# A change to a kernel

A Trainium2 kernel in Tile. Each change is traced through the code before it is run; then its result is given, and at the end why.

## The inputs

From the reference program:

~~~python
kernel_name = 'mk_seq_preln_d1_jaxref_r4_6d8ef3'
~~~

The reference program's inputs, by name, type and shape:

~~~text
L0_attn_x: float32 [8, 512, 512]
L0_attn_Wq: float32 [512, 512]
L0_attn_Wk: float32 [128, 512]
L0_attn_Wv: float32 [128, 512]
L0_attn_memory: float32 [128, 128]
L0_attn_memory_norm: float32 [128, 1]
L0_attn_memory_weight: float32 [1]
L0_ffn_router_w: float32 [16, 512]
L0_ffn_e_bias: float32 [16]
L0_ffn_gate_up_proj: float32 [16, 384, 512]
L0_ffn_down_proj: float32 [16, 512, 192]
L0_ffn_shared_gate_w: float32 [192, 512]
L0_ffn_shared_up_w: float32 [192, 512]
L0_ffn_shared_down_w: float32 [512, 192]
~~~

## The kernel

This version passes the check below. Parts that the changes do not touch are left out, as marked.

~~~python
from collections import deque
from contextlib import ExitStack, nullcontext
import concourse.bass as bass
import concourse.tile as tile
from concourse import mybir
from concourse.bass import ds
from concourse._compat import with_exitstack
F32 = mybir.dt.float32
F16 = mybir.dt.float16
BF16 = mybir.dt.bfloat16
I32 = mybir.dt.int32
U32 = mybir.dt.uint32
U16 = mybir.dt.uint16
# ... lines 14 to 16 left out
PSUM = bass.MemoryType.PSUM
DRAM = bass.MemoryType.DRAM
D = 512
S = 512
E = 16
I = 192
WS = 64.0
IWS = 1.0 / WS
SPAN = 64.0
XW = 1024 + 4 * E
SGW = 2 * I + E
GRP = 8
# ... lines 29 to 40 stand in the diff
C_J = C_ESEG + 16
C_LI = C_J + 16
C_SH = C_LI + 16
C_UT = C_SH + 16
C_P = C_UT + 128
C_TOT = C_P + 1
P_BLK = 0
# ... lines 48 to 53 left out
def geometry(nb):
    ntok = nb * S
# ... lines 56 to 59 left out
def body(ctx, tc, x, wqkv, memn, mw, rw, ebias, wgu, wdn, sgu, sdn, cst, pst, tio, out, dbg=None, nb=8):
    nc = tc.nc
    NTOK, SEG, NT = geometry(nb)
    NROW = E * SEG + 128
    con = ctx.enter_context(tc.tile_pool(name="con", bufs=1))
    dr = ctx.enter_context(tc.tile_pool(name="dr", bufs=1, space=DRAM))
# ... lines 66 to 69 left out
    half = con.tile([128, 2], F32, name="half")
    nc.vector.memset(half, 0.5)
    cmx = con.tile([128, 1], F32, name="cmx")
    nc.vector.memset(cmx, 0.0)
    xp_d = dr.tile([NTOK, D], F32, name="xp_d")
    q_d = dr.tile([nb, 4, 512, 512], F16, name="q_d")
    k_d = dr.tile([nb, 512, 512], F16, name="k_d")
    v_d = dr.tile([nb, 128, 4, 2, 128], F32, name="v_d")
    xs_d = dr.tile([NROW, XW], U16, name="xs_d")
# ... lines 79 to 89 stand in the diff
    def layernorm_stats(pool, src, n, tag):
        st = pool.tile([128, n, 6], F32, name=f"st{tag}")
        mv = pool.tile([128, n, 2], F32, name=f"mv{tag}")
        rs = pool.tile([128, n], F32, name=f"rs{tag}")
        for i in range(n):
            nc.vector.bn_stats(st[:, i, :], src[:, i, :])
            nc.vector.bn_aggr(mv[:, i, :], st[:, i, :])
        nc.gpsimd.tensor_scalar(rs, mv[:, :, 1], 1e-5, None, ALU.add)
        nc.gpsimd.tensor_tensor(rs, rs, mhalf[:, 0:n], ALU.pow)
        return mv, rs
    with ExitStack() as c0:
# ... lines 101 to 115 left out
        def normalize(b, t):
# ... lines 117 to 121 left out
            row = a3.tile([128, 1024], F16, name="row", bufs=4)
            nc.vector.tensor_scalar(mv[:, 0, 0:1], mv[:, 0, 0:1], -1.0, None, ALU.mult)
            nc.gpsimd.tensor_scalar(xn, x4[:, t, :], mv[:, 0, 0:1], rs[:, 0:1], ALU.add, ALU.mult)
# ... lines 125 to 130 left out
        with tc.manual_schedule(engines={EN.SP, EN.Activation, EN.DVE, EN.Pool}):
# ... lines 132 to 146 left out
            def first_norm(t, mv, rs):
                xn = a2.tile([128, 512], F32, name="xn", bufs=3)
                row = a3.tile([128, 1024], F16, name="row", bufs=4)
                nc.vector.tensor_scalar(xn, x4[:, t, :], mv[:, 0, 0:1], rs[:, 0:1], ALU.subtract, ALU.mult)
# ... lines 151 to 156 left out
            for t in range(4):
                first_norm(t, *st.pop(t))
                if t < 2:
                    st[t + 2] = first_stats(t + 2)
            for c in range(4):
                nc.vector.scalar_tensor_tensor(wl[:, c, :], wf[c], WS, wh[:, c, :], ALU.mult, ALU.subtract)
            if nb > 1:
# ... lines 164 to 170 left out
        nc.vector.tensor_scalar(wcol, wcol, 1.0, None, ALU.add)
        nc.vector.reciprocal(wcol, wcol)
        vscale = con.tile([128, 1], F32, name="vscale")
        nc.vector.tensor_scalar(vscale, wcol, -IWS, IWS, ALU.mult, ALU.add)
        nc.vector.tensor_scalar(mm[:, 0:128], mm[:, 0:128], wcol, None, ALU.mult)
# ... lines 176 to 183 left out
        for g in range(4):
            q2 = w0.tile([128, 2, 512], F16, name=f"qlp{g}")
            nc.vector.tensor_scalar(q2[:, 1, :], zero, pc[:, P_COL + 4 + g : P_COL + 5 + g], None, ALU.add)
            qlp.append(q2)
        blk = w0.tile([128, 64], BF16, name="blk")
        nc.vector.tensor_copy(blk, pc[:, P_BQ : P_BQ + 64])
        def project(ps, xT, f0):
            terms = [(wh, c, k) for c in range(4) for k in (c, 4 + c)] + [(wl, c, c) for c in range(4)]
            for n, (w, c, k) in enumerate(terms):
                nc.tensor.matmul(ps, w[:, c, f0 : f0 + 128], xT[:, k, :], start=n == 0, stop=n == 11)
        def memory_part(b, g, sg, more=0):
            x4 = x4s[b]
            me = a2.tile([128, 4, 128], F32, name="me")
            for u in range(2):
# ... lines 198 to 206 left out
                nc.vector.tensor_tensor(
                    me[:, 2 * u : 2 * u + 2, :], am[:, :, 0:128], rd.unsqueeze(2).to_broadcast([128, 2, 128]), ALU.mult
                )
            xc = x4[:, :, g * 128 : (g + 1) * 128]
            nc.gpsimd.tensor_tensor(xc, xc, me, ALU.add)
            if g == 3:
                nc.gpsimd.dma_start(xp_d[b * S : (b + 1) * S, :].rearrange("(t p) d -> p t d", p=128), x4)
        held, after = deque(), deque()
        for b in range(nb):
# ... lines 216 to 223 left out
            nc.vector.tensor_scalar(kb, kb, kb, 1.0 / (S * S), ALU.mult, ALU.mult)
            nc.vector.scalar_tensor_tensor(kl, kp, IWS, kh, ALU.mult, ALU.subtract)
            sqk = a2.tile([128, 512], BF16, name="sqk")
            nc.scalar.activation(sqk, kp, AF.Square, scale=IWS)
            nc.scalar.dma_start(kv[:, 0:4:2, :], kh.unsqueeze(1).to_broadcast([128, 2, 512]))
            nc.sync.dma_start(kv[:, 1, :], kl)
            sqs = []
            for g in range(4):
                qp = pp.tile([128, 512], F32, name="pj")
                project(qp, xT, g * 128)
                if after:
                    after.popleft()()
# ... lines 236 to 238 left out
                nc.vector.scalar_tensor_tensor(ql[:, 0, :], qp, IWS, qh, ALU.mult, ALU.subtract)
                sq = a2.tile([128, 512], BF16, name="sq", bufs=5)
                nc.scalar.activation(sq, qp, AF.Square, scale=IWS)
                sqs.append(sq)
                if g == 0 and b + 2 < nb:
                    late = load_x(b + 2, 4)
                if b + 1 < nb:
                    normalize(b + 1, g)
                qv = q_d[b, g].rearrange("(f t) n -> f t n", t=4)
                nc.scalar.dma_start(qv[:, 0:2, :], qh.unsqueeze(1).to_broadcast([128, 2, 512]))
# ... lines 249 to 255 left out
                nc.vector.scalar_tensor_tensor(ex, ex, 1.0, th, ALU.add, ALU.mult)
                nc.vector.scalar_tensor_tensor(ex, ex, 2.0, th, ALU.add, ALU.mult)
                nc.vector.scalar_tensor_tensor(sg, qp, IWS, ex, ALU.mult, ALU.max)
                held.append((b, g, sg))
                if len(held) > 3:
                    memory_part(*held.popleft())
# ... lines 262 to 284 left out
            def bound(b=b, nx=nx, kb=kb, kv=kv):
# ... lines 286 to 291 left out
                nc.vector.tensor_scalar(qc[:, 0:2], qk[:, 1:3], qc[:, 2:3], None, ALU.mult)
                nc.gpsimd.tensor_tensor(qc[:, 0:2], qc[:, 0:2], half, ALU.pow)
                nc.vector.tensor_tensor(qc[:, 2:3], qc[:, 0:1], qc[:, 1:2], ALU.add)
                nc.vector.tensor_tensor(cmx, cmx, qc[:, 2:3], ALU.max)
                nc.vector.tensor_scalar(
                    qc[:, 3:4], qc[:, 0:1], pc[:, P_COL + 3 : P_COL + 4], pc[:, P_COL + 1 : P_COL + 2], ALU.mult, ALU.add
                )
                kc = kst[b % 2]
                nc.scalar.activation(
                    kc[:].rearrange("p (a n) -> p a n", a=4),
                    ones16.unsqueeze(1).to_broadcast([128, 4, 128]),
                    AF.Copy,
                    scale=qc[:, 3:4],
                )
                nc.sync.dma_start(kv[:, 3, :], kc)
            after.append(bound)
# ... lines 308 to 314 stand in the diff
            fl = con.tile([1, 2], F32, name="fl")
            fli = con.tile([1, 1], I32, name="fli")
            nc.vector.reduce_max(fl[:, 0:1], cp, AX.X)
            nc.vector.tensor_scalar(fl[:, 1:2], fl[:, 0:1], 0.25 * 1.02, SPAN, ALU.mult, ALU.is_le)
            nc.vector.tensor_copy(fli, fl[:, 1:2])
        with tc.issue_after(turned.ins):
            for more in range(1, len(held) + 1):
                memory_part(*held.popleft(), more)
    tight = nc.values_load(fli[0:1, 0:1], min_val=0, max_val=1, skip_runtime_bounds_check_because="it is a comparison")
    with tc.If(tight < 1):
        with ExitStack() as cg:
            gp = cg.enter_context(tc.tile_pool(name="gp", bufs=2))
            gs = cg.enter_context(tc.tile_pool(name="gs", bufs=4, space=PSUM))
            gt = cg.enter_context(tc.tile_pool(name="gt", bufs=2, space=PSUM))
            for b in range(nb):
                kt = gp.tile([128, 4, 512], F16, name="gk")
                nc.sync.dma_start(kt, k_d[b].rearrange("(j p) n -> p j n", p=128))
                for g in range(4):
                    qt = gp.tile([128, 4, 512], F16, name="gq")
                    nc.sync.dma_start(qt, q_d[b, g].rearrange("(j p) n -> p j n", p=128))
                    mt = gt.tile([8, 512], F32, name="mt")
                    for t in range(4):
                        mx = gp.tile([128, 8], F32, name="mx")
                        for h in range(8):
                            j, r = h // 2, 64 * (h % 2)
                            sp = gs.tile([128, 512], F32, name="sp")
                            nc.tensor.matmul(
                                sp, qt[r : r + 64, j, t * 128 : (t + 1) * 128], kt[r : r + 64, j, :], start=True, stop=True
                            )
                            nc.vector.reduce_max(mx[:, h : h + 1], sp, AX.X)
                        nc.tensor.transpose(mt[:, t * 128 : (t + 1) * 128], mx, ident)
                    m2 = gp.tile([8, 2, 512], F16, name="m2")
                    nc.vector.tensor_scalar(m2[:, 0, :], mt, -1.0 / 64.0, None, ALU.mult)
                    nc.vector.scalar_tensor_tensor(m2[:, 1, :], mt, -1.0 / 64.0, m2[:, 0, :], ALU.mult, ALU.subtract)
                    rows = q_d[b, g].rearrange("(h r) n -> h r n", r=64)
                    nc.sync.dma_start(rows[:, 19, :], m2[:, 0, :])
# ... lines 351 to 356 stand in the diff
    wp = ctx.enter_context(tc.tile_pool(name="wp", bufs=1))
    sg_w = wp.tile([128, 4 * 2 * SGW], F16, name="sg_w")
    sd_w = wp.tile([128, 1536], F16, name="sd_w")
    eb = wp.tile([128, 16], F32, name="eb")
    msum = wp.tile([128, 16], F16, name="msum")
    nc.vector.memset(msum, 0.0)
    ids = wp.tile([128, NTOK // 128], I32, name="ids")
# ... lines 364 to 374 left out
    sm = ctx.enter_context(tc.tile_pool(name="sm", bufs=2))
# ... lines 376 to 378 left out
    fill_d = dr.tile([128, XW], U16, name="fill_d")
    def behind(ins):
        return nullcontext() if ins is None else tc.issue_after(ins.ins)
# ... lines 382 to 386 left out
    both = []
    ROWS = "other rows of the sorted buffer"
    OUTS = "other rows of the output"
    def ffn_up(ps, xt, wt, w, reg=None):
        n = 0
        for c in range(4):
            for xk, wo in ((c, 0), (c, 1), (4 + c, 0)):
                o = (2 * c + wo) * w
                rhs = wt[:, o : o + w] if reg is None else wt[:, ds(reg + o, w)]
                m = nc.tensor.matmul(ps, xt[:, xk, :], rhs, start=n == 0, stop=n == 11)
                n += 1
        return m
    def ffn_turn(pst, h):
        pt = pst.tile([128, 256], F32, name="m")
        nc.tensor.transpose(pt[:, 0:128], h[:, 0:128], ident)
        nc.tensor.transpose(pt[:, 128:256], h[:, 128:256], ident)
        hh = sm.tile([128, 256], F16, name="hh")
        hl = sm.tile([128, 256], F16, name="hl")
        nc.scalar.activation(hh, pt, AF.Copy)
        nc.vector.tensor_tensor(hl, pt, hh, ALU.subtract)
        return hh, hl
    def ffn_down(psy, hh, hl, wt, reg=None):
        py = psy.tile([128, 512], F32, name="m")
        for i, (l, o, r) in enumerate(
# ... lines 411 to 417 left out
        ):
            rhs = wt[0:r, o : o + 512] if reg is None else wt[0:r, ds(reg + o, 512)]
            last[PE] = nc.tensor.matmul(py, l, rhs, start=i == 0, stop=i == 4)
        return py
    def glu(ps, table):
        h = sm.tile([128, 256], F32, name="h")
        if table:
            nc.scalar.activation(h[:, 0:192], ps[:, 0:192], AF.Silu, scale=IWS)
            nc.vector.scalar_tensor_tensor(h[:, 0:192], ps[:, 192:384], IWS, h[:, 0:192], ALU.mult, ALU.mult)
        else:
            nc.scalar.activation(h[:, 0:192], ps[:, 0:192], AF.Tanh, scale=0.5 * IWS)
            nc.vector.scalar_tensor_tensor(h[:, 0:192], h[:, 0:192], 1.0, ps[:, 0:192], ALU.add, ALU.mult)
            nc.vector.scalar_tensor_tensor(h[:, 0:192], ps[:, 192:384], 0.5 * IWS * IWS, h[:, 0:192], ALU.mult, ALU.mult)
        nc.vector.tensor_copy(h[:, 192:256], h[:, 128:192])
        return h
    class List:
        def __init__(self, n, final):
            self.n, self.final, self.regs = n, final, {}
        def count(self, psm):
            ct = psm.tile([16, 1], F32, name="m")
            nc.tensor.matmul(ct, msum, ones16[:, 0:1], start=True, stop=True)
            ci = sm.tile([16, 1], I32, name="ci", bufs=1)
            nc.vector.tensor_scalar(ci, ct, 127.0 if self.final else 0.0, None, ALU.add)
            nc.vector.tensor_scalar(ci, ci, 7, None, ALU.arith_shift_right)
            self.av = av = sm.tile([16, 1], F32, name="av", bufs=1)
            nc.vector.tensor_tensor(av, ci, done, ALU.subtract)
            self.av16 = sm.tile([16, 1], F16, name="av16", bufs=1)
            nc.vector.tensor_copy(self.av16, av)
            self.from_ = done
            if self.final:
                self.from_ = sm.tile([16, 1], F32, name="from", bufs=1)
                nc.vector.scalar_tensor_tensor(self.from_, ct, 1.0 / 128.0, av, ALU.mult, ALU.subtract)
        def ends(self, psm):
# ... lines 451 to 457 left out
            cus = sm.tile([16, 3], F32, name="cus", bufs=1)
            nc.vector.tensor_copy(cus[:, 0:w], cu[:, 0:w])
            self.af = sm.tile([16, n], F32, name="af", bufs=1)
            nc.vector.tensor_scalar(self.af, tis[:, 0:n], cus[:, 0:1], None, ALU.is_ge)
            self.bc = sm.tile([16, 2], F32, name="bc", bufs=1)
# ... lines 463 to 465 left out
            nc.vector.tensor_scalar(self.bc[:, 0:1], self.bc[:, 0:1], 128.0, float(SEG), ALU.mult, ALU.add)
            self.cus = cus
            if self.final:
                self.left = sm.tile([1, 1], I32, name="left", bufs=1)
# ... lines 470 to 472 left out
        def rows(self, psm):
# ... lines 474 to 479 left out
            self.ei = sm.tile([1, n], I32, name="eif" if self.final else "ei", bufs=1 if self.final else 5)
            nc.vector.tensor_scalar(self.ei, er[:, 0, :], float(E - 1), None, ALU.min)
            d0 = sm.tile([1, 2], F32, name="d0", bufs=1)
            nc.vector.tensor_scalar(d0[:, 0:1], self.from_[0:1, :], 128.0, 128.0, ALU.mult, ALU.add)
            bf = sm.tile([1, n], F32, name="bf", bufs=1)
            nc.vector.scalar_tensor_tensor(bf, tis[0:1, 0:n], 128.0, er[:, 1, :], ALU.mult, ALU.add)
            self.bi = sm.tile([1, n], I32, name="bif" if self.final else "bi", bufs=1 if self.final else 5)
            nc.vector.tensor_scalar(self.bi, bf, d0[:, 0:1], float(E * SEG), ALU.add, ALU.min)
            if self.final:
                nc.vector.tensor_tensor(d0[:, 1:2], done[0:1, :], self.from_[0:1, :], ALU.subtract)
                nc.vector.tensor_tensor(bf, er[:, 2, :], tis[0:1, 0:n], ALU.subtract)
                of = sm.tile([1, n], F16, name="of", bufs=1)
                nc.vector.tensor_scalar(of, bf, d0[:, 1:2], 128.0, ALU.add, ALU.mult)
# ... lines 493 to 502 left out
        def values(self, what, engine, t, top):
            g = t // GRP
            key = (what, engine, g)
            if key not in self.regs:
                src = self.ei if what == "e" else self.bi
                with behind(last.get(engine)):
                    _, v = nc.values_load_multi_w_load_instructions(
                        src[0:1, g * GRP : min(self.n, g * GRP + GRP)],
                        engines=[engine],
                        min_val=0,
                        max_val=top,
                        skip_runtime_bounds_check_because="the list is clamped to the buffer and to the experts",
                    )
                self.regs[key] = v
            return self.regs[key][t - g * GRP]
    queue = deque()
    pipe = deque([None, None])
    SP, ACT, PE = mybir.EngineType.SP, mybir.EngineType.Activation, mybir.EngineType.PE
    class Page:
        def __init__(self, lst, t, nw, no, pool, keep=None):
            self.pool, self.keep = pool, keep
            self.lst, self.t, self.nw, self.no, self.stage, self.reg = lst, t, nw, no, 0, None
        def load(self, stage):
            if stage >= 1 and self.stage < 1:
                base = self.lst.values("b", SP, self.t, E * SEG)
                ev = self.lst.values("e", SP, self.t, E - 1)
                self.xr = rt.tile([128, 8, 128], F16, name="xr")
                i1 = nc.sync.dma_start_transpose(self.xr.bitcast(U16), xs_d[ds(base, 128), 0:1024])
                self.mt = rt.tile([128, 4], U16, name="mt", bufs=8)
                i2 = nc.sync.dma_start(self.mt, xs_d[ds(base, 128), ds(ev * 4 + 1024, 4)])
                last[SP] = i2
                for i in (i1, i2):
                    free_of(i, row_writes[self.nw :], ROWS)
                    row_reads.append(i)
                self.stage = 1
            if stage >= 2 and self.stage < 2 and self.keep is None:
                ea = self.lst.values("e", ACT, self.t, E - 1)
                self.wt = dwp.tile([128, 1536], F16, name="dw")
                last[ACT] = nc.scalar.dma_start(self.wt, dn_d[ds(ea, 1)].rearrange("o p n -> (o p) n"))
                self.stage = 2
        def up(self, psm, table):
            ep = self.lst.values("e", PE, self.t, E - 1)
            ps = psm.tile([128, 384], F32, name="m")
            last[PE] = ffn_up(ps, self.xr, gu, 384, ep * 3072)
            if self.keep is not None:
                self.wt, self.reg = self.keep, ep * 1536
            self.h = glu(ps, table)
        def store(self, py):
# ... lines 551 to 553 left out
            if self.lst.final:
                on = nc.vector.tensor_scalar(y, py, weight, self.lst.mask[:, self.t : self.t + 1], ALU.mult, ALU.mult)
            else:
                on = nc.vector.tensor_scalar(y, py, weight, None, ALU.mult)
            ids = [self.mt[:, 2:4].bitcast(I32)]
            n = len(out_adds)
            if n > 1:
                two = pool.tile([128, n], I32, name="two")
                with behind(on):
                    for k in range(n):
                        nc.vector.tensor_scalar(two[:, k : k + 1], ids[0], float(n), float(k), ALU.mult, ALU.add)
                ids = [two[:, k : k + 1] for k in range(n)]
            for k, adds in enumerate(out_adds):
                i = nc.gpsimd.indirect_dma_start(
# ... lines 568 to 573 left out
                    compute_op=ALU.add,
                )
                free_of(i, out_writes[self.no :], OUTS)
                for other in out_adds:
                    if other is not adds:
                        free_of(i, other[len(both) :], OUTS)
                adds.append(i)
    def advance(u, psu, pst, psy, table):
        a, b = pipe
        if u is not None:
            u.load(2)
            u.up(psu, table)
        if b is not None:
            b.halves = ffn_turn(pst, b.h)
        if a is not None:
            a.store(ffn_down(psy, *a.halves, a.wt, a.reg))
        for d, nxt in enumerate(list(queue)[0:2]):
            nxt.load(2 - d)
        pipe.popleft()
        pipe.append(u)
    with ExitStack() as c1:
        at = c1.enter_context(tc.tile_pool(name="at", bufs=2))
# ... lines 596 to 598 left out
        ps_v = c1.enter_context(tc.tile_pool(name="ps_v", bufs=1, space=PSUM))
        early = ExitStack()
        ps_x = early.enter_context(tc.tile_pool(name="ps_x", bufs=1, space=PSUM))
        ps_m = early.enter_context(tc.tile_pool(name="ps_e", bufs=1, space=PSUM))
        turns = 0
        wst = c1.enter_context(tc.tile_pool(name="wst", bufs=1))
        wloads, wjobs, wlate = deque(), deque(), deque()
        def stage(parts, n):
            box = []
            def fetch():
# ... lines 609 to 617 left out
                box.append(t)
            wloads.append(fetch)
            return box
        def split(box, o, n, hi, lo, p0=0, then=None):
            def job():
                src = box[0][:, o : o + n]
                nc.gpsimd.tensor_scalar(hi(), src, WS, 0.0, ALU.mult, ALU.add)
                def rest():
                    h = lo() if p0 else hi()
                    with behind(last.get("pv")):
                        nc.vector.scalar_tensor_tensor(lo(), src[p0:128, :], WS, h, ALU.mult, ALU.subtract)
                    if then is not None:
                        then()
                return rest
            wjobs.append((job, o == 0))
# ... lines 633 to 640 left out
        def add_down(src, keep, then):
            w = []
            def tile():
                if not w:
                    w.append(keep if keep is not None else wst.tile([128, 1536], F16, name="w16"))
                return w[0]
# ... lines 647 to 658 left out
        def weights(n):
            while wlate:
                wlate.popleft()()
            for _ in range(n):
                if wjobs:
                    job, first = wjobs.popleft()
                    if first and wloads:
                        wloads.popleft()()
                    wlate.append(job())
        def small_loads():
            nc.sync.dma_start(eb, ebias.partition_broadcast(128))
            nc.sync.dma_start(tis, tio[0:n_tis].partition_broadcast(16))
            fill = at.tile([128, 4, XW], U16, name="rows", bufs=1)[:, 0, :]
            nc.vector.memset(fill, 0)
            nc.vector.tensor_copy(
                fill[:, 1024:XW].bitcast(I32).rearrange("p (e k) -> p e k", k=2)[:, :, 1], fidx.to_broadcast([128, E])
            )
            nc.sync.dma_start(fill_d, fill)
            nc.sync.dma_start(xs_d[E * SEG : E * SEG + 128, :], fill)
            nc.sync.dma_start(out[NTOK : NTOK + 128, :], fill[:, 0:1024].bitcast(F32))
        def fill_before(e):
            with behind(last["ld"]):
                i = nc.sync.dma_start(xs_d[e * SEG : e * SEG + 128, :], fill_d)
# ... lines 682 to 688 stand in the diff
                turns += 1
                if ps_x is not None and turns % 3 == 0:
# ... lines 691 to 704 stand in the diff
                    vt[:, kc, 32 * h : 32 * h + 32],
                    pt[h // 2][:, h % 2, :],
# ... lines 707 to 734 stand in the diff
                xn = tf.tile([128, 512], F32, name="f32t")
                nc.vector.tensor_scalar(xn, xs[:, t % 2, :], mv[:, 0, 0:1], rs[:, 0:1], ALU.subtract, ALU.mult)
                rowf = rows[:, t, 0:1024].bitcast(F16)
                nc.vector.tensor_copy(rowf[:, 0:512], xn)
                nc.vector.tensor_tensor(rowf[:, 512:1024], xn, rowf[:, 0:512], ALU.subtract)
# ... lines 740 to 746 stand in the diff
                def load(self, stage):
                    pass
                def up(self, psm, table):
                    ps = psm.tile([128, SGW], F32, name="m")
                    ffn_up(ps, xts[self.t], sg_w, SGW)
                    self.h = glu(ps, table)
                    nc.scalar.activation(s[:, self.t, :], ps[:, 384:400], AF.Tanh, scale=0.5 * IWS)
                def store(self, py):
                    t = self.t
                    y = tf.tile([128, 512], F32, name="f32t")
                    nc.vector.scalar_tensor_tensor(y, py, IWS, x1[t // 2][:, t % 2, :], ALU.mult, ALU.add)
                    r0 = b * S + t * 128
                    i = nc.sync.dma_start(out[r0 : r0 + 128, :], y)
                    free_of(i, out_adds[0], OUTS)
                    out_writes.append(i)
# ... lines 762 to 808 stand in the diff
            return [Page(lst, t, len(row_writes), no, tf) for t in range(lst.n)]
        def fill(n):
            for _ in range(n):
                if queue:
                    advance(queue.popleft(), ps_m, ps_m, ps_m, False)
        def router(b, rows, s):
            sb = sm.tile([128, 4, 16], F32, name="sb", bufs=1)
            m8 = sm.tile([128, 4, 8], F32, name="m8", bufs=1)
            i8 = sm.tile([128, 4, 8], U32, name="i8", bufs=1)
            oh = sm.tile([128, 4, 4, 16], F32, name="oh", bufs=1)
            mk = sm.tile([128, 4, 16], F16, name="mk", bufs=1)
            def choose(t0=0, t1=4):
                f4 = [128, t1 - t0, 4, 16]
                w = slice(t0, t1)
                nc.vector.tensor_scalar(s[:, w], s[:, w], 0.5, 0.5, ALU.mult, ALU.add)
                nc.vector.tensor_tensor(
                    sb[:, w], s[:, w], eb.unsqueeze(1).to_broadcast([128, t1 - t0, 16]), ALU.add
                )
                for t in range(t0, t1):
                    nc.vector.max(m8[:, t, :], sb[:, t, :])
                    nc.vector.max_index(i8[:, t, :], m8[:, t, :], sb[:, t, :])
                nc.vector.tensor_copy(m8[:, w, 0:4], i8[:, w, 0:4])
                jx = cs[:, C_J : C_J + 16].unsqueeze(1).unsqueeze(1).to_broadcast(f4)
                nc.vector.tensor_tensor(oh[:, w], m8[:, w, 0:4].unsqueeze(3).to_broadcast(f4), jx, ALU.is_equal)
                with nc.allow_low_precision("sums of zeros and a one"):
                    nc.vector.reduce_sum(mk[:, w], oh[:, w].rearrange("p t k e -> p t e k"), AX.X)
            def weigh(t0=0, t1=4):
                n = t1 - t0
                f4 = [128, n, 4, 16]
                w = slice(t0, t1)
                pos = ps_m.tile([128, 4, 16], F32, name="m")[:, 0:n]
                for t in range(t0, t1):
                    nc.tensor.matmul(pos[:, t - t0, :], ones16, msum, start=True, stop=False)
                    for u in range(t0, t):
                        nc.tensor.matmul(pos[:, t - t0, :], ones16, mk[:, u, :], start=False, stop=False)
                    nc.tensor.matmul(pos[:, t - t0, :], ut16, mk[:, t, :], start=False, stop=True)
                nc.vector.tensor_tensor(s[:, w], s[:, w], mk[:, w], ALU.mult)
                ws = sm.tile([128, 4], F32, name="ws")[:, 0:n]
                nc.vector.reduce_sum(ws, s[:, w], AX.X)
                nc.vector.tensor_scalar(ws, ws, 1e-20, None, ALU.add)
                nc.vector.reciprocal(ws, ws)
                nc.vector.tensor_scalar(ws, ws, IWS, None, ALU.mult)
                meta = rows[:, w, 1024:XW].bitcast(F32).rearrange("p t (e k) -> p t e k", k=2)
                nc.vector.tensor_tensor(
                    meta[:, :, :, 0], s[:, w], ws.unsqueeze(2).to_broadcast([128, n, 16]), ALU.mult
                )
                nc.vector.tensor_copy(
                    meta.bitcast(I32)[:, :, :, 1],
                    ids[:, 4 * b + t0 : 4 * b + t1].unsqueeze(2).to_broadcast([128, n, 16]),
                )
                sl = sm.tile([128, 4, 16], F32, name="sl", bufs=1)[:, 0:n]
                eseg = cs[:, C_ESEG : C_ESEG + 16].unsqueeze(1).to_broadcast([128, n, 16])
                nc.vector.tensor_tensor(sl, pos, eseg, ALU.add)
                nc.vector.tensor_tensor(oh[:, w], oh[:, w], sl.unsqueeze(2).to_broadcast(f4), ALU.mult)
                slf = sm.tile([128, 4, 4], F32, name="slf", bufs=1)[:, 0:n]
                nc.vector.reduce_sum(slf, oh[:, w], AX.X)
                sli = sm.tile([128, 4, 4], I32, name="sli", bufs=2)[:, 0:n]
                nc.vector.tensor_copy(sli, slf)
                for t in range(t0, t1):
                    nc.vector.tensor_tensor(msum, msum, mk[:, t, :], ALU.add)
                return [lambda t=t: scatter(sli, t, t - t0) for t in range(t0, t1)]
            def scatter(sli, t, u):
                for k in range(4):
                    i = nc.gpsimd.indirect_dma_start(
                        xs_d,
                        bass.IndirectOffsetOnAxis(ap=sli[:, u, k : k + 1].bitcast(U32), axis=0),
                        rows[:, t, :],
                        None,
                        bounds_check=NROW - 1,
                        oob_is_err=True,
                    )
                    free_of(i, row_writes, ROWS)
# ... lines 881 to 945 stand in the diff
        while wjobs or wlate:
            weights(1)
        final = List(n_last, True)
        for part in (final.count, final.ends, final.rows):
            part(ps_m)
            fill(1)
    fin = ctx.enter_context(tc.tile_pool(name="fin", bufs=10))
    dn = None
    dloads = deque()
    def last_pages(lst, t0, t1, nw, no):
        with ExitStack() as c2:
# ... lines 957 to 959 left out
            old = len(queue)
            queue.extend(Page(lst, t, nw, no, fin, dn) for t in range(t0, t1))
            while queue:
                advance(queue.popleft(), ps_u, ps_t, ps_y, True)
                old -= 1
                for _ in range(DNL if old > 0 else E):
                    if dloads:
                        e = dloads.popleft()
                        with behind(last[SP]):
                            nc.sync.dma_start(dn[:, e * 1536 : e * 1536 + 1536], dn_d[e])
            for _ in range(2):
                advance(None, ps_u, ps_t, ps_y, True)
    n_main = n_last - SPARE
    last_pages(final, 0, n_main, len(row_writes), 4 * nb)
    left = nc.values_load(
        final.left[0:1, 0:1], min_val=0, max_val=NT, skip_runtime_bounds_check_because="it is a count of pages"
    )
    with tc.If(left > n_main):
        rest = List(SPARE, True)
        rest.ei, rest.bi = final.ei[:, n_main:n_last], final.bi[:, n_main:n_last]
        rest.mask = final.mask[:, n_main:n_last]
        last.clear()
        row_writes.clear()
        out_writes.clear()
        both.clear()
        for adds in out_adds:
            adds.clear()
        last_pages(rest, 0, SPARE, 0, 0)
# ... lines 988 to 1012 left out
def arrays_of(inputs):
    import numpy as np
    g = {k.split("_", 2)[2]: np.asarray(v) for k, v in inputs.items()}
    nb = g["x"].shape[0]
    ntok, seg, ntile = geometry(nb)
# ... lines 1018 to 1033 left out
    return {k: np.ascontiguousarray(v) for k, v in a.items()}, nb
def kernel(**inputs):
# ... lines 1036 to 1038 left out
    arrays, nb = arrays_of(inputs)
    ntok = nb * S
# ... lines 1041 to 1046 left out
    with tile.TileContext(nc, schedule_with_timeline_sim=True) as tc:
        body(tc, *args, o, nb=nb)
    r = run_bass_kernel_spmd(nc, [{f"in_{k}": a for k, a in arrays.items()}], core_ids=[0])
    return np.asarray(r.results[0]["out_0"])[:ntok].reshape(nb, S, D)
~~~

## The check

Each version is built for the chip and then run in the instruction-level simulator with its race detector on. The run must end, and the outputs must be finite and agree with the reference within bounds. A version can fail by a data race, a semaphore race, a deadlock, NaN or inf, wrong values, a read of memory that it has not written, or a refusal by the build. The simulator fills memory that was never written with NaN and refuses most reads of bytes that still belong to an earlier tile. Tile gives a tile its slot at its first write; tiles of one tag take their slots in the order in which the code first writes them, while other ready work may be reordered; a deadlock over slots is found when the kernel is built.

## Change 1, to the kernel above

~~~diff
--- before.py
+++ after.py
@@ -29,12 +29,11 @@
 FIRST = 1
 RATE = 0.75
 SPARE = 8
-KEEP = 0
 NOTH = 8
+NOTH2 = 8
 LAG = 1
 DNL = 2
 EARLY = 10
-FAST = 1000
 FILLS = (4, 1, 1, 1)
 C_ID = 0
 C_ESEG = C_ID + 128
@@ -79,11 +78,14 @@
     dn_d = dr.tile([E, 128, 1536], F16, name="dn_d")
     ld = ctx.enter_context(tc.tile_pool(name="ld", bufs=2))
     last = {}
-    def load(b, qg, g):
+    def load(b, qg, g, half):
         kt = ld.tile([128, 2, 512], F16, name="kt")
         nc.sync.dma_start(kt, k_d[b, g * 256 : (g + 1) * 256, :].rearrange("(j p) n -> p j n", p=128))
         qt = ld.tile([128, 2, 512], F16, name="qt")
-        nc.sync.dma_start(qt, q_d[b, qg, g * 256 : (g + 1) * 256, :].rearrange("(j p) n -> p j n", p=128))
+        n = slice(0, 512) if half is None else slice(256 * half, 256 * half + 256)
+        nc.sync.dma_start(
+            qt[:, :, 0 : n.stop - n.start], q_d[b, qg, g * 256 : (g + 1) * 256, n].rearrange("(j p) n -> p j n", p=128)
+        )
         vt = ld.tile([128, 4, 128], F32, name="vt")
         last["ld"] = nc.sync.dma_start(vt, v_d[b, :, :, g, :])
         return kt, qt, vt
@@ -308,7 +310,7 @@
         memory_part(*held.popleft())
         with tc.high_priority(offset=200):
             after.popleft()()
-        first = load(0, 0, 0)
+        first = load(0, 0, 0, None)
         with tc.high_priority(offset=200):
             cp = pn.tile([1, 128], F32, name="nrm")
             turned = nc.tensor.transpose(cp, cmx, ident)
@@ -351,6 +353,7 @@
                     nc.sync.dma_start(rows[:, 23, :], m2[:, 1, :])
             nc.sync.dma_start(first[1], q_d[0, 0, 0:256, :].rearrange("(j p) n -> p j n", p=128))
     cuts = {b: 16 * (b + 1) - 15 for b in range(FIRST, nb - 1)}
+    cuts[nb - 1] = 16 * nb - 8 - 15
     cuts = {b: n - cuts.get(b - 1, 0) for b, n in cuts.items()}
     n_last = NT - sum(cuts.values())
     n_tis = max([n_last] + list(cuts.values()))
@@ -682,7 +685,7 @@
             free_of(i, row_writes, ROWS)
             free_of(i, row_reads, ROWS)
             row_writes.append(i)
-        def scores(kt, qt, kc):
+        def scores(kt, qt, kc, half):
             nonlocal turns
             pt = []
             for j in range(2):
@@ -691,14 +694,34 @@
                     sp = ps_x.tile([128, 2, 512], F32, name="sx")
                 else:
                     sp = ps_s.tile([128, 2, 512], F32, name="sp")
-                for i in range(2):
-                    r = slice(64 * i, 64 * i + 64)
-                    nc.tensor.matmul(sp[:, i, :], kt[r, j, kc * 128 : (kc + 1) * 128], qt[r, j, :], start=True, stop=True)
+                if half is None:
+                    for i in range(2):
+                        r = slice(64 * i, 64 * i + 64)
+                        nc.tensor.matmul(
+                            sp[:, i, :], kt[r, j, kc * 128 : (kc + 1) * 128], qt[r, j, :], start=True, stop=True
+                        )
+                else:
+                    k0 = (2 * kc + j) * 128
+                    for h in range(4):
+                        r = slice(64 * (h % 2), 64 * (h % 2) + 64)
+                        o = sp[:, h % 2, 256 * (h // 2) : 256 * (h // 2) + 256]
+                        nc.tensor.matmul(o, kt[r, h // 2, k0 : k0 + 128], qt[r, h // 2, 0:256], start=True, stop=True)
                 p = pb.tile([128, 2, 512], F32, name="p")
                 nc.scalar.activation(p, sp, AF.Exp, scale=0.25)
                 pt.append(p)
             return pt
-        def values(pv, vt, kc, pt):
+        def values(pv, vt, kc, pt, half):
+            if half is not None:
+                for j in range(2):
+                    for h in range(4):
+                        nc.tensor.matmul(
+                            pv[32 * h : 32 * h + 32, 0:256],
+                            vt[:, 2 * kc + j, 32 * h : 32 * h + 32],
+                            pt[j][:, h % 2, 256 * (h // 2) : 256 * (h // 2) + 256],
+                            start=kc + j == 0,
+                            stop=kc + j == 2,
+                        )
+                return
             for h in range(4):
                 nc.tensor.matmul(
                     pv[32 * h : 32 * h + 32, :],
@@ -707,28 +730,32 @@
                     start=kc == 0,
                     stop=kc == 3,
                 )
-        def gather_heads(pv, qg, g, x1):
+        def gather_heads(pv, qg, g, x1, half):
+            t0, n = (0, 4) if half is None else (2 * half, 2)
             pe = tf.tile([128, 512], F32, name="f32t")
-            last["pv"] = nc.vector.tensor_copy(pe, pv)
+            last["pv"] = nc.vector.tensor_copy(pe[:, 0 : n * 128], pv[:, 0 : n * 128])
             def rest():
-                ptr = ps_m.tile([128, 4, 4, 32], F32, name="m")
-                for t in range(4):
+                ptr = ps_m.tile([128, 4, 4, 32], F32, name="m")[:, 0:n]
+                for t in range(n):
                     nc.tensor.transpose(ptr[:, t].rearrange("p h d -> p (h d)"), pe[:, t * 128 : (t + 1) * 128], ident)
-                rc = sm.tile([128, 4, 4], F32, name="rc")
+                rc = sm.tile([128, 4, 4], F32, name="rc")[:, 0:n]
                 nc.vector.reciprocal(rc, ptr[:, :, :, 16])
-                ad = sm.tile([128, 4, 4, 16], F32, name="ad", bufs=1)
-                nc.vector.tensor_tensor(ad, ptr[:, :, :, 0:16], rc.unsqueeze(3).to_broadcast([128, 4, 4, 16]), ALU.mult)
+                ad = sm.tile([128, 4, 4, 16], F32, name="ad", bufs=1)[:, 0:n]
+                nc.vector.tensor_tensor(ad, ptr[:, :, :, 0:16], rc.unsqueeze(3).to_broadcast([128, n, 4, 16]), ALU.mult)
                 f0 = qg * 128 + g * 64
-                for u in range(2):
-                    xc = x1[u][:, :, f0 : f0 + 64]
-                    nc.vector.tensor_tensor(xc, xc, ad[:, 2 * u : 2 * u + 2].rearrange("p t h d -> p t (h d)"), ALU.add)
+                for u in range(0, n, 2):
+                    xc = x1[(t0 + u) // 2][:, :, f0 : f0 + 64]
+                    nc.vector.tensor_tensor(xc, xc, ad[:, u : u + 2].rearrange("p t h d -> p t (h d)"), ALU.add)
             return rest
-        soon = deque()
+        soons = [deque(), deque()]
+        held = {}
         nothing = lambda: None
-        def after_batch(b, x1):
-            xts = []
-            rows = at.tile([128, 4, XW], U16, name="rows", bufs=1)
-            s = sm.tile([128, 4, 16], F32, name="s", bufs=1)
+        def after_batch(b, x1, half=None):
+            xts = {}
+            if half != 1:
+                held["rows"] = at.tile([128, 4, XW], U16, name="rows", bufs=1)
+                held["s"] = sm.tile([128, 4, 16], F32, name="s", bufs=1)
+            rows, s = held["rows"], held["s"]
             def norm_rows(t):
                 xs = x1[t // 2]
                 mv, rs = layernorm_stats(sm, xs[:, t % 2 : t % 2 + 1, :], 1, "1")
@@ -740,7 +767,7 @@
             def turn(t):
                 xt = at.tile([128, 8, 128], F16, name="xt", bufs=3)
                 nc.sync.dma_start_transpose(xt, rows[:, t, 0:1024].bitcast(F16))
-                xts.append(xt)
+                xts[t] = xt
             class Shared:
                 def __init__(self, t):
                     self.t, self.wt, self.reg = t, sd_w, None
@@ -762,47 +789,52 @@
             def shared(t):
                 pace["credit"] -= 1.0
                 advance(Shared(t), ps_m, ps_m, ps_m, False)
-            route = router(b, rows, s)
-            for t in range(4):
-                soon.append(lambda t=t: norm_rows(t))
-            for t in range(3):
-                soon.append(lambda t=t: turn(t))
-            soon.append(nothing)
-            soon.append(lambda: shared(0))
-            soon.append(lambda: turn(3))
-            for t in range(1, 4):
-                soon.append(lambda t=t: shared(t))
-            soon.extend([route[0], nothing, lambda: [f() for f in route[1]()]])
-            if b in cuts:
+            if half != 1:
+                held["route"] = router(b, rows, s)
+            choose, weigh = held["route"]
+            soon = soons[-1 if half is not None else 0]
+            if half is None:
+                for t in range(4):
+                    soon.append(lambda t=t: norm_rows(t))
+                for t in range(3):
+                    soon.append(lambda t=t: turn(t))
+                soon.append(nothing)
+                soon.append(lambda: shared(0))
+                soon.append(lambda: turn(3))
+                for t in range(1, 4):
+                    soon.append(lambda t=t: shared(t))
+                soon.extend([choose, nothing, lambda: [f() for f in weigh()]])
+            elif half == 0:
+                for t in range(2):
+                    soon.append(lambda t=t: norm_rows(t))
+                for t in range(2):
+                    soon.append(lambda t=t: turn(t))
+                soon.append(nothing)
+                for t in range(2):
+                    soon.append(lambda t=t: shared(t))
+                soon.extend([lambda: choose(0, 2), lambda: [f() for f in weigh(0, 2)]])
+            if half != 1 and b in cuts:
                 lst = List(cuts[b], False)
                 soon.append(lambda: lst.count(ps_m))
                 soon.append(lambda: lst.ends(ps_m))
                 soon.append(lambda: lst.rows(ps_m))
-                soon.extend([nothing] * NOTH)
-                soon.append(lambda: queue.extend(pages(lst, 4 * (b + 1))))
-            if b == nb - 1:
-                soon.clear()
+                soon.extend([nothing] * (NOTH if half is None else NOTH2))
+                soon.append(lambda: queue.extend(pages(lst, 4 * (b + 1) if half is None else 4 * b + 2)))
+            if half == 1:
+                flush()
                 both.extend(out_adds[0])
                 out_adds.append(list(both))
-                for t in range(2):
+                for t in range(2, 4):
                     norm_rows(t)
                     turn(t)
                 fill(FILLS[0])
-                for t in range(2):
-                    norm_rows(t + 2)
-                    if t == 0:
-                        turn(2)
+                for t in range(2, 4):
                     shared(t)
-                turn(3)
-                route[0](0, 2)
-                shared(2)
-                for f in route[1](0, 2):
-                    f()
-                    fill(FILLS[1])
-                shared(3)
-                route[0](2, 4)
+                choose(2, 4)
+                fill(FILLS[1])
+                later = weigh(2, 4)
                 fill(FILLS[2])
-                for f in route[1](2, 4):
+                for f in later:
                     f()
                     fill(FILLS[3])
         def pages(lst, no):
@@ -881,65 +913,70 @@
                     free_of(i, row_reads, ROWS)
                     row_writes.append(i)
             return choose, weigh
-        groups = [(b, qg, g) for b in range(nb) for qg in range(4) for g in range(2)]
+        groups = [(b, qg, g, None) for b in range(nb - 1) for qg in range(4) for g in range(2)]
+        groups += [(nb - 1, qg, g, half) for half in range(2) for qg in range(4) for g in range(2)]
+        steps = [(i, kc) for i, group in enumerate(groups) for kc in range(4 if group[3] is None else 2)]
         ops = {0: first}
         x1s = {}
         prev = None
         rests = deque([nothing] * (LAG))
         def finish(prev):
             i, kc, pv, pt = prev
-            b, qg, g = groups[i]
-            values(pv, ops[i][2], kc, pt)
-            if kc == 3:
+            b, qg, g, half = groups[i]
+            values(pv, ops[i][2], kc, pt, half)
+            if kc == (3 if half is None else 1):
                 del ops[i]
-                rest = gather_heads(pv, qg, g, x1s[b])
+                rest = gather_heads(pv, qg, g, x1s[b], half)
                 if (qg, g) == (3, 1):
-                    x1 = x1s.pop(b)
-                    return lambda: (rest(), after_batch(b, x1))
+                    x1 = x1s[b]
+                    return lambda: (rest(), after_batch(b, x1, half))
                 return rest
             return nothing
+        def flush():
+            for soon in soons:
+                while soon:
+                    soon.popleft()()
         pace = {"credit": 0.0}
         rate = [0.0 if b <= FIRST else RATE for b in range(nb)]
         n_jobs = len(wjobs)
         pairs = -(-n_jobs // (32 * min(nb, FIRST + 1) - 6))
-        for i, (b, qg, g) in enumerate(groups):
-            if (qg, g) == (0, 0):
+        for step, (i, kc) in enumerate(steps):
+            b, qg, g, half = groups[i]
+            if kc == 0 and (qg, g) == (0, 0) and half != 1:
                 x1s[b] = [x1p.tile([128, 2, 512], F32, name="x1") for _ in range(2)]
                 for u in range(2):
                     r0 = b * S + u * 256
                     nc.sync.dma_start(x1s[b][u], xp_d[r0 : r0 + 256, :].rearrange("(t p) d -> p t d", p=128))
-            if i == EARLY:
+            if i == EARLY and kc == 0:
                 early.close()
                 ps_x = None
                 ps_m = c1.enter_context(tc.tile_pool(name="ps_m", bufs=3, space=PSUM))
-            for kc in range(4):
-                if kc == 0:
-                    pv = ps_v.tile([128, 512], F32, name="pv")
-                if kc == 1 and i + 1 < len(groups):
-                    ops[i + 1] = load(*groups[i + 1])
-                cur = (i, kc, pv, scores(ops[i][0], ops[i][1], kc))
-                if len(rests) > LAG:
-                    rests.popleft()()
-                if prev is not None:
-                    rests.append(finish(prev))
-                prev = cur
-                if (i, kc) == (0, 1):
-                    small_loads()
-                if i == 0 and kc > 0:
-                    wloads.popleft()()
-                if i > 0:
-                    weights(pairs)
-                if b == 2 and (i * 4 + kc) % 2 == 0:
-                    fill_before((i * 4 + kc - 64) // 2)
-                for _ in range(2 if (4 * i + kc) % FAST == 0 else 1):
-                    if soon:
-                        soon.popleft()()
-                pace["credit"] = min(pace["credit"] + rate[b], 2.0)
-                if pace["credit"] >= 1.0 and len(queue) > (KEEP if b == nb - 1 else 0):
-                    advance(queue.popleft(), ps_m, ps_m, ps_m, False)
-                    pace["credit"] -= 1.0
-        while soon:
-            soon.popleft()()
+            if kc == 0:
+                pv = ps_v.tile([128, 512], F32, name="pv")
+            if kc == 1 and i + 1 < len(groups):
+                ops[i + 1] = load(*groups[i + 1])
+            cur = (i, kc, pv, scores(ops[i][0], ops[i][1], kc, half))
+            if len(rests) > LAG:
+                rests.popleft()()
+            if prev is not None:
+                rests.append(finish(prev))
+            prev = cur
+            if step == 1:
+                small_loads()
+            if i == 0 and kc > 0:
+                wloads.popleft()()
+            if i > 0:
+                weights(pairs)
+            if b == 2 and step % 2 == 0:
+                fill_before((step - 64) // 2)
+            for soon in soons:
+                if soon:
+                    soon.popleft()()
+            pace["credit"] = min(pace["credit"] + rate[b], 2.0)
+            if pace["credit"] >= 1.0 and queue:
+                advance(queue.popleft(), ps_m, ps_m, ps_m, False)
+                pace["credit"] -= 1.0
+        flush()
         rests.append(finish(prev))
         while rests:
             rests.popleft()()
~~~

### Trace

1. The diff in order.
- Constants: `KEEP` and `FAST` go, `NOTH2 = 8` comes.
- `load`: new `half`; `qt` may be filled only in columns 0:256.
- `first`: passes None.
- `cuts`: gains an entry for batch 7.
- `scores`, `values`: a half form using tags `sp`, `p` and the `pv` bank.
- `gather_heads`: n = 2 or 4 tiles of `f32t`, `m`, `rc`, `ad`.
- `after_batch`: two lists `soons`, a dict `held` with `rows`, `s` and the router.
- Driver: a flat `steps`; batch 7 has 16 groups of 2 steps; `flush`.

2. `load`. `qt[:, :, 0 : n.stop - n.start]` writes 256 columns from q columns 0:256 or 256:512. The half form reads `qt[r, h // 2, 0:256]`, all written. A None group reads 512 and gets `slice(0, 512)`. The fallback branch rewrites `first[1]` in full, and group 0 has half None at nb = 8.

3. Do the half scores put two row tiles in one bank? `sp` is [128,2,512] F32, two 2 KiB banks. h=0 and h=2 use rows 0:64 and bank 0; h=1 and h=3 use rows 64:128 and bank 1. Row tiles therefore stay in separate banks. h=2 starts with `start=True` in the bank h=0 wrote; the Trainium skill's PSUM page says that this clears bits and not data, and h=0 never accumulates again. Keys: k0 = (2kc+j)*128 gives 0, 128, 256, 384, inside `kt`'s 512.

4. Half values. Chunk 2kc+j of `vt` meets `pt[j][:, h % 2, 256 * (h // 2)...]`, exactly where head h was written. kc+j runs 0, 1, 1, 2: start on the first, stop on the last. The four heads write quadrants 32h, and the PSUM page gives bits per bank and quadrant, so h=1's start does not disturb h=0. The sum covers all 512 keys.

5. `gather_heads`: the copy reads `pv[:, 0:256]`, the transposes read `pe` columns 0:256. For half 1, t0 = 2, u = 0 selects `x1[1]`, tokens 256 to 511; half 0 selects `x1[0]`. Shapes [128,2,4,16] agree with the broadcast.

6. Does the load ring survive groups of two steps? In step (i,1) `load` of i+1 reuses the slot of i-1. The last read of i-1 was `finish(prev)` in step (i,0), earlier in code. `ops[i+1]` exists at (i+1,0). `pv` of i is copied out in (i+1,0), and the next pv is first written in (i+1,1). With LAG = 1 a rest runs two steps after its finish, thus at (i+2,0), before that step's finish makes a new `pe`. The bufs of `tf` are left out, but each step still adds at most one `f32t` user from both lists together, as step 7's schedule shows.

7. Do the two lists overlap on single-buffer tags? Local steps of batch 7: `after_batch(6)` runs at 2 and pops from step 2. Its 16 items end with weigh at 17; count, ends, rows at 18, 19, 20; eight nothings; extend at 29. Half 0 ends at 15, finishes at 16, so `after_batch(7, x1, 0)` runs at 18. Norms at 18 and 19, turns at 20 and 21, shared at 23 and 24, choose 25, weigh 26, count 27, ends 28, rows 29. So `rows`, `s`, `oh`, `mk` of batch 6 were last used at 17, before the new first writes. `msum` is read by batch 6's count at 18 and changed at 26. `av`, `cus`, `af` of batch 6 are finished at 20, before 27. The order holds, by only one step at `rows`.

8. Remaining half 0 items: eight nothings from 30, extend at 38, past local step 31; `flush()` after the loop runs them before the last rest calls half 1. Half 1 fetches `held["rows"]`, writes tiles 2 and 3, fills `xts[2]`, `xts[3]`, then `choose(2, 4)` and `weigh(2, 4)`. `msum` by then contains tiles 0 and 1, and `range(t0, t)` adds only tile 2 for tile 3. Slots are correct.

9. Are there always enough full pages? Totals 17, 33, ..., 97, then 128-8-15 = 105. The comprehension reads the old dict, giving 17, 16, 16, 16, 16, 16, 8. After half of batch 7, 120 pages' worth of rows lie in 16 segments; the floors sum to at least 120-15 = 105. The bound is met exactly. `n_last` shrinks by 8; NT is left out but does not change. `GRP` 8 covers the new list in one group.

10. Declared independence. Half 0 pages carry `no` = 30: `out_writes` 28 and 29 are Shared(0) and (1) and stay ordered before their adds. The pipe is FIFO, so those stores are issued before the pages' adds. Batch 6 pages have 28, and hold no token of batch 7. Their `nw` is taken at step 29, after eight scatter groups of half 0, which only keeps extra dependencies. Later scatters go past the full pages, so `free_of(i, row_reads, ROWS)` remains true. `both` is extended at half 1, so earlier adds stay ordered against both new lists.

11. `ei` and `bi` have bufs=5 and now seven lists. List 7 (step 29) takes the slot of list 2, list 6 that of list 1. A list is queued at local 29 of the next batch and drained at about 32*0.75-4 = 20 pages a batch against 16, so list 2 was read two or more batches earlier. Batch 6's pages left over go to `last_pages`, which already counts `old`.

12. Names. `held` was a deque and `half` a tile in `body`. The deque is emptied by `memory_part` before rebinding; `bound` reads `half` only when popped from `after`, inside c0. `flush` is defined before any `after_batch` call. The lambdas in `after_batch` hold its own `choose` and `weigh`. `x1s[b]` is no longer popped, which retains only a Python reference.

13. Weighing: no fault found. The riskiest access is the half 0 page load beside half 1's scatters with the dependency removed; it is closed by the floor to full pages in `List.count` together with `4 * b + 2`. Residual risk lies in unseen pool depths and slot pressure. The forecast is a pass.

Verdict before the run: it passes the check (chance of passing: 82 in 100).

### Result

The version passed the check.

## Why change 1 passed

A near version failed with a data race:

~~~text
PsumBankConflict: PSUM bank conflict (core 0): PE WRITE(sp_16565) and the earlier PE WRITE(sp_16565) both use PSUM bank 0, partitions 0-31, and nothing orders them: the earlier instruction is PE instruction #8360 and engine PE is only synchronized with PE instructions through #8314. PSUM collision: two Tensor Engine matmuls from different row tiles (stationary operands at SBUF partitions 0 and 64, tiling mode 64x128) write the same PSUM bank quadrant (partitions 0-127 and 0-127) without ordering. The PE array runs different row tiles of one tiling mode concurrently; on trn2 this is NRT error 1004 (PSUM_COLLISION) at 4 or more fp32 columns per matmul and silently wrong sums at 1-2 columns.
[cut]
~~~

From that version to this one (the hunks that bear on the fault; 5 others are left out):

~~~diff
--- before.py
+++ after.py
@@ -705,5 +705,5 @@
                     for h in range(4):
                         r = slice(64 * (h % 2), 64 * (h % 2) + 64)
-                        o = sp[:, h // 2, 256 * (h % 2) : 256 * (h % 2) + 256]
+                        o = sp[:, h % 2, 256 * (h // 2) : 256 * (h // 2) + 256]
                         nc.tensor.matmul(o, kt[r, h // 2, k0 : k0 + 128], qt[r, h // 2, 0:256], start=True, stop=True)
                 p = pb.tile([128, 2, 512], F32, name="p")
@@ -718,5 +718,5 @@
                             pv[32 * h : 32 * h + 32, 0:256],
                             vt[:, 2 * kc + j, 32 * h : 32 * h + 32],
-                            pt[j][:, h // 2, 256 * (h % 2) : 256 * (h % 2) + 256],
+                            pt[j][:, h % 2, 256 * (h // 2) : 256 * (h // 2) + 256],
                             start=kc + j == 0,
                             stop=kc + j == 2,
~~~

The four-head half form of `scores` is where this could most easily break. Heads alternate between SBUF rows 0:64 and 64:128 through `r = slice(64 * (h % 2), ...)`, so they alternate between two row tiles.

`o = sp[:, h % 2, 256 * (h // 2) : ...]` puts heads 0 and 2 (rows 0:64) in one 2 KiB bank and heads 1 and 3 (rows 64:128) in the other. Only matmuls of one row tile share a bank.

The near version had `sp[:, h // 2, 256 * (h % 2) : ...]`. Heads 0 and 1, from partitions 0 and 64, then wrote different columns of one bank with no order between them. The message states exactly this: two PE writes to one `sp` tile in bank 0, stationary operands at SBUF partitions 0 and 64, tiling mode 64x128. It does not name the heads; a pair such as 0 and 1 is likely.

The rule is in the message and in the Trainium skill's PSUM page: different row tiles of one tiling mode may not write the same bank and quadrant at once, even in disjoint columns. `values` reads `pt[j][:, h % 2, 256 * (h // 2) : ...]`, so each head's probabilities are taken from where they were put.

On a chip. No chip run of this version is shown, and a pass in the simulator leaves that open.

The trace in hindsight. The forecast was right. Step 3 decided it: it asked about row tiles and closed the question with the correct bank map. Step 4 confirmed the matching read.

Step 11 is false where it says "Batch 6's pages left over go to `last_pages`". Half 1 and the final list first call `fill` for 4+1+1+2+3 = 11 pages from the front of the queue, so most of the leftovers go there.

The recounts in steps 7, 9 and 10 hold: weigh at 17, the new `rows` at 18, 105 full pages, `no` = 30. The doubt about `tf` depth and slot pressure, which rested on left-out lines, is settled for the build and simulator by the pass. Step 13 names another access as riskiest; the near version failed at the place closed in step 3. Step 13 is also wrong to say that `4 * b + 2` helps to close that access: it becomes `no`, which only selects from `out_writes` in `store`, while the page load uses `nw` and `row_writes`. The floor to full pages in `List.count` is what keeps half 1's scatters off those full pages. The "eight scatter groups" of step 10 are eight scatters, four for each of two tiles.

To carry over. When a change packs more heads into one PSUM tile, list each matmul's stationary start partition beside its bank, and check that unordered matmuls from different row tiles of one tiling mode never share a bank and quadrant. Then check that the reader uses the same head-to-bank map.
